# A change to a kernel

A Trainium2 kernel in raw Bass. Each change is traced through the code before it is run; then its result is given, and at the end why.

## The inputs

The reference program's inputs, by name, type and shape:

~~~text
L0_attn_x: float32 [4, 1024, 256]
L0_attn_mask: bool [512, 512]
L0_attn_Wq: float32 [256, 256]
L0_attn_Wk: float32 [256, 256]
L0_attn_Wv: float32 [256, 256]
L0_attn_Wout: float32 [256, 256]
L0_ffn_gate_w: float32 [10, 256]
L0_ffn_gate_b: float32 [10]
L0_ffn_expert_w: float32 [8, 256, 256]
L0_ffn_expert_b: float32 [8, 256]
L1_attn_Wq: float32 [256, 256]
L1_attn_Wk: float32 [16, 256]
L1_attn_Wv: float32 [16, 256]
L1_ffn_w_freq_real: float32 [256, 256]
L1_ffn_w_freq_imag: float32 [256, 256]
L1_ffn_bias: float32 [256]
~~~

## The kernel

This version passes the check below. Parts that the changes do not touch are left out, as marked.

~~~python
from contextlib import ExitStack
import numpy as np
import concourse.bass as bass
from concourse import mybir
F32 = mybir.dt.float32
BF16 = mybir.dt.bfloat16
U32 = mybir.dt.uint32
ALU = mybir.AluOpType
ACT = mybir.ActivationFunctionType
AX = mybir.AxisListType
P = 128
B, S, D, H = 4, 1024, 256, 16
DH = D // H
KC = D // P
TILES = B * S // P
CHUNK = 4
CHUNKS = TILES // CHUNK
CT = CHUNK * P
HG = 4
GROUPS = B * H // HG
GF = HG * DH
HALVES = 2 * GROUPS
HQ = S // 2
KT = S // P
# ... lines 25 to 29 left out
VW = 32
EXPERTS, NULLS = 8, 2
GATES = EXPERTS + NULLS
EPS = 1e-5
SCALE = DH ** -0.5
SCRATCH = 9216
def ge(engine, semaphore, value):
    if isinstance(value, int) and value <= 0:
        return
    engine.wait_ge(semaphore, value)
def ge_bare(engine, semaphore, value):
# ... lines 41 to 47 stand in the diff
    def then(self, instruction, bare=False):
        instruction.then_inc(self.semaphore, 1)
        self.count += 1
        (ge_bare if bare else ge)(self.engine, self.semaphore, self.base + self.count)
def chunk_loop(engine, body, first, last=CHUNKS - 1, chain=None, per_chunk=0):
    lead, loops = 1, (CHUNKS - 4) // 2
    for c in range(first, lead):
        body(0, c)
    before = chain.count if chain else 0
    with engine.Fori(0, loops) as J:
        if chain:
            chain.base, chain.count = J * (2 * per_chunk), before
        body(J, lead)
        body(J, lead + 1)
        assert not chain or chain.count == before + 2 * per_chunk, (chain.count, before)
    if chain:
        chain.base = (loops - 1) * 2 * per_chunk
    for c in range(lead + 2 * loops, last + 1):
        body(0, c)
def on(J, u, by=0):
    return not isinstance(J, int) or 0 <= u + by < CHUNKS
class Memory:
    def __init__(self, nc, ctx):
        def sb(name, shape, dt=F32):
            return ctx.enter_context(nc.sbuf_tensor(name, shape, dt))
# ... lines 73 to 75 left out
        self.mean = sb("mean_first", [P, TILES])
        self.rstd = sb("rstd_first", [P, TILES])
# ... lines 78 to 80 left out
        self.scratch = sb("scratch", [P, SCRATCH])
# ... lines 82 to 93 left out
        self.bias = sb("bias_sb", [1, D])
# ... lines 95 to 97 left out
        self.minus_half = sb("minus_half", [P, CHUNK])
        self.minus_one = sb("minus_one", [P, CHUNK])
        self.ones = sb("ones_row", [1, P])
        self.psum = ctx.enter_context(nc.psum_tensor("psum", [P, 8, 512], F32))
class Loads:
    def __init__(self, nc, ctx):
        def sem(name):
            return ctx.enter_context(nc.semaphore(name))
# ... lines 106 to 111 left out
def setup(nc, m, io, loads):
    with ExitStack() as ctx:
        block = ctx.enter_context(nc.Block())
        @block.sync
        def _(sp):
            for c in range(2):
                load_x(sp, m, io, c, loads.x_first[c])
# ... lines 119 to 125 left out
        def _(dve):
            dve.memset(m.eps[:, :], EPS)
            dve.memset(m.minus_half[:, :], -0.5)
            dve.memset(m.minus_one[:, :], -1.0)
            dve.memset(m.ones[:, :], 1.0)
def load_x(sp, m, io, c, semaphore):
    x_view = io["x"].rearrange("(t p) d -> p t d", p=P)
    sp.dma_start(m.x[:, c * CHUNK:(c + 1) * CHUNK, :], x_view[:, c * CHUNK:(c + 1) * CHUNK, :]).then_inc(semaphore, 16)
def load_later_weights(sp, m, io, loads):
    for dst, name in zip(dft_views(m), ("dft_cos", "dft_sin", "dft_minus_cos", "w_real", "w_imag")):
        sp.dma_start(dst, chunked(io[name])).then_inc(loads.dft, 16)
        loads.n_dft += 16
    rest = [(m.gate_b[:, :], io["gate_b"]), (m.bias[:, :], io["bias"]),
# ... lines 139 to 143 left out
    for dst, src in rest:
        sp.dma_start(dst, src).then_inc(loads.rest, 16)
        loads.n_rest += 16
class Stacks:
    EARLY_HALVES, EARLY_GROUPS = 3, 2
    def __init__(self, nc, ctx, m, layer, q_dram, k_dram):
        self.m, self.shared, self.q_dram, self.k_dram = m, layer == 1, q_dram, k_dram
        self.q_loaded = [ctx.enter_context(nc.semaphore(f"q_loaded{i}_{layer}")) for i in range(4)]
        self.k_loaded = [ctx.enter_context(nc.semaphore(f"k_loaded{i}_{layer}")) for i in range(2)]
    def of_group(self, dram, g):
        b, hg = g // (GROUPS // B), g % (GROUPS // B)
        return dram[bass.ds(b, 1), :, bass.ds(hg * GF, GF), :].rearrange("o s (h d) t -> d (o s) h t", h=HG)
    def load_q(self, sp, J, r):
        slot, qh = r % 4, r % 2
        src = self.of_group(self.q_dram, 2 * J + r // 2)[:, :, :, qh * HQ:(qh + 1) * HQ]
        for j, part in enumerate(Q_PARTS):
            sp.dma_start(self.m.q_stack[j * DH:(j + 1) * DH, slot, :, :],
                         src[:, part, :, :]).then_inc(self.q_loaded[slot], 16)
    def load_k(self, sp, J, r):
        slot = r % 2
        if self.shared:
            b = (2 * J + r) // (GROUPS // B)
            src = self.k_dram[bass.ds(b, 1), :, :, :].rearrange("o s (h d) t -> d (o s) h t", h=1)
        else:
            src = self.of_group(self.k_dram, 2 * J + r)
        for j, part in enumerate(K_PARTS):
            one = src[:, part, :, :]
            if self.shared:
                one = one.to_broadcast([DH, HG, S])
            sp.dma_start(self.m.k_stack[j * DH:(j + 1) * DH, slot, :, :], one).then_inc(self.k_loaded[slot], 16)
def dft_views(m):
    flat = m.z[:, :, :, :].rearrange("p g t n -> p (g t n)")
    W = KC * D
    return [flat[:, i * W:(i + 1) * W].rearrange("p (c n) -> p c n", c=KC) for i in range(7)]
def projection(nc, m, layer, stacks, io, loads=None):
# ... lines 179 to 184 left out
    with ExitStack() as ctx:
        def sem(name):
            return ctx.enter_context(nc.semaphore(f"{name}_{layer}"))
        stats_ready, rstd_ready, xln_ready = sem("stats_ready"), sem("rstd_ready"), sem("xln_ready")
        xt_full, xt_ready = sem("xt_full"), sem("xt_ready")
# ... lines 190 to 195 left out
        stored = [sem("q_stored"), sem("k_stored")]
# ... lines 197 to 199 left out
        W = CHUNK * D
        xln = [cut(i * W, W).rearrange("p (t d) -> p t d", t=CHUNK) for i in range(2)]
# ... lines 202 to 206 left out
        mv = ctx.enter_context(nc.sbuf_tensor(f"mv_{layer}", [P, 2, CHUNK, 2], F32))
        var = ctx.enter_context(nc.sbuf_tensor(f"var_{layer}", [P, CHUNK], F32))
        rstd = ctx.enter_context(nc.sbuf_tensor(f"rstd_{layer}", [P, 2, CHUNK], F32))
        blocks, rows = (KC, KB), (P, KR)
        banks = (Q_BANK, K_BANK)
        def in_psum(i):
            return m.psum[0:rows[i], banks[i]:banks[i] + blocks[i], :]
        def at(J, u):
            return 2 * J + u, u % 2, J + u // 2, u % 2
        block = ctx.enter_context(nc.Block())
        @block.sync
        def _(sp):
            def body(J, u):
# ... lines 220 to 232 stand in the diff
                    sp.wait_ge(low[i], c + 1)
                    dst = dram[bass.ds(b, 1), :, :, qh * CT:(qh + 1) * CT]
                    if i == 1 and shared:
                        sp.dma_start(dst.rearrange("o s r t -> r (o s) t"),
                                     parts[i][0:KR, :, 0, :]).then_inc(stored[i], 16)
                    else:
                        sp.dma_start(dst.rearrange("o s (c r) t -> r (o s c) t", r=P),
                                     parts[i][:, :, :, :].rearrange("p s c t -> p (s c) t")).then_inc(stored[i], 16)
            if loads:
                for c in range(2, CHUNKS):
                    load_x(sp, m, io, c, loads.x_rest)
                load_later_weights(sp, m, io, loads)
            chunk_loop(sp, body, 0)
            sp.wait_ge(stored[0], 16 * CHUNKS)
            sp.wait_ge(stored[1], 16 * CHUNKS)
            if loads:
                sp.wait_ge(loads.rest, loads.n_rest)
        @block.gpsimd
        def _(pool):
            chain = Chain(pool, pool_steps)
            def body(J, u):
# ... lines 254 to 257 left out
                chain.then(pool.tensor_tensor(var[:, :], mv[:, nxt, :, 1], m.eps[:, :], ALU.add))
                pool.tensor_tensor(rstd[:, nxt, :], var[:, :], m.minus_half[:, :], ALU.pow).then_inc(rstd_ready, 1)
            chunk_loop(pool, body, -2, chain=chain, per_chunk=1)
# ... lines 261 to 267 left out
        def _(dve):
            chain = Chain(dve, dve_steps)
            def body(J, u):
                c = 2 * J + u
                if on(J, u, 1):
                    nxt = (u + 1) % 2
                    dve.wait_ge(rstd_ready, c + 2)
                    ge(dve, xt_ready, c)
                    for t in range(CHUNK):
                        ins = dve.tensor_scalar(xln[nxt][:, t, :], m.x[:, bass.ds((c + 1) * CHUNK + t, 1), :],
                                                mv[:, nxt, t, 0:1], rstd[:, nxt, t:t + 1], ALU.subtract, ALU.mult)
                    ins.then_inc(xln_ready, 1)
                    if not shared:
                        dve.tensor_copy(m.mean[:, bass.ds((c + 1) * CHUNK, CHUNK)], mv[:, nxt, :, 0])
                        dve.tensor_copy(m.rstd[:, bass.ds((c + 1) * CHUNK, CHUNK)], rstd[:, nxt, :])
                if on(J, u, 2):
                    if loads and isinstance(J, int):
                        sem, n = (loads.x_first[c + 2], 16) if c + 2 < 2 else (loads.x_rest, 16 * (CHUNKS - 2))
                        dve.wait_ge(sem, n)
                    if loads and not isinstance(J, int):
                        dve.wait_ge(loads.x_rest, 16 * (CHUNKS - 2))
                    for t in range(CHUNK):
                        ins = dve.bn_stats(bn[:, t, :], m.x[:, bass.ds((c + 2) * CHUNK + t, 1), :])
                    chain.then(ins, bare=True)
                    for t in range(CHUNK):
                        ins = dve.bn_aggr(mv[:, u % 2, t, :], bn[:, t, :])
# ... lines 294 to 296 left out
                for i in range(2):
                    r = slice(0, rows[i])
                    dve.wait_ge(high[i], c + 1)
                    dve.tensor_tensor(rests[i][r, 0:blocks[i], :], in_psum(i), parts[i][r, 0, 0:blocks[i], :],
                                      ALU.subtract).then_inc(rest[i], 1)
                    dve.wait_ge(middle[i], c + 1)
                    dve.tensor_tensor(parts[i][r, 2, 0:blocks[i], :], rests[i][r, 0:blocks[i], :],
                                      parts[i][r, 1, 0:blocks[i], :], ALU.subtract).then_inc(low[i], 1)
            chunk_loop(dve, body, -2, chain=chain, per_chunk=1)
        @block.scalar
        def _(act):
            def take_high(i, c):
                act.wait_ge(full[i], c + 1)
                ge(act, stored[i], 16 * c)
# ... lines 311 to 316 left out
            def body(J, u):
# ... lines 318 to 322 left out
                if on(J, u, 1):
                    act.wait_ge(xt_full, c + 2)
                    ge(act, v_full, c)
# ... lines 326 to 331 left out
                if shared:
                    dst = m.v[:, bass.ds(b * (GROUPS // B), 1), qh * CHUNK:(qh + 1) * CHUNK, 0:DH]
                    act.copy(dst.rearrange("p o t n -> p (o t) n"), v_new[:, :, 0:DH]).then_inc(v_copied, 1)
                    return
                for hg in range(GROUPS // B):
                    dst = m.v[:, bass.ds(b * (GROUPS // B) + hg, 1), qh * CHUNK:(qh + 1) * CHUNK, :]
                    ins = act.copy(dst.rearrange("p o t n -> p (o t) n"), v_new[:, :, hg * GF:(hg + 1) * GF])
                ins.then_inc(v_copied, 1)
            chunk_loop(act, body, -1)
        @block.tensor
        def _(pe):
            def body(J, u):
                c, par, _, _ = at(J, u)
                nxt = (u + 1) % 2
                if on(J, u):
                    pe.wait_ge(xt_ready, c + 1)
                    for i, w in enumerate((wq, wk)):
                        ge(pe, rest[i], c)
# ... lines 350 to 355 left out
                if on(J, u, 1):
                    pe.wait_ge(xln_ready, c + 2)
                    ge(pe, xt_ready, c + 1)
                    for t in range(CHUNK):
                        for k in range(KC):
                            ins = pe.transpose(m.psum[:, XT_BANK + k, t * P:(t + 1) * P],
                                               xln[nxt][:, t, k * P:(k + 1) * P], m.ident[:, :])
                    ins.then_inc(xt_full, 1)
                if not on(J, u):
                    return
                ge(pe, v_copied, c)
# ... lines 367 to 374 left out
            chunk_loop(pe, body, -1)
def attention(nc, m, layer, stacks, loads=None):
    shared = layer == 1
    S_BANK, ST_BANK, ST_BANKS, PV_BANK = 0, 4, 3, 7
    P_SLOTS = 4
    UNITS = HG * QT
    with ExitStack() as ctx:
        def sem(name):
            return ctx.enter_context(nc.semaphore(f"{name}_{layer}"))
# ... lines 384 to 415 left out
        def fold_copies(act):
            for i, (dst, scale) in enumerate(((a_t, 1.0 / D), (nb_t, 1.0 / D), (m.fold[:, :, :], 1.0))):
                act.wait_ge(transforms, i + 1)
                act.activation(dst, m.psum[:, FOLD_BANKS[i], :].rearrange("p (c n) -> p c n", c=KC), ACT.Copy,
                               scale=scale).then_inc(scaled if i < 2 else folded, 1)
# ... lines 421 to 442 left out
        def loop(engine, period, chain=None, per_period=0):
            for n in range(FIRST, LOOP_FROM):
                period(0, n)
            before = chain.count if chain else 0
            with engine.Fori(0, LOOPS) as J:
                if chain:
                    chain.base, chain.count = J * (PER * per_period), before
                for r in range(LOOP_FROM, LOOP_FROM + PER):
                    period(J, r)
                assert not chain or chain.count == before + PER * per_period
            if chain:
                chain.base = (LOOPS - 1) * PER * per_period
            for n in range(LOOP_FROM + PER * LOOPS, LAST + 1):
                period(0, n)
# ... lines 457 to 464 left out
        def _(sp):
            def period(J, r):
# ... lines 467 to 469 left out
                if not static or stacks.EARLY_HALVES <= n + 3 < HALVES:
                    stacks.load_q(sp, J, r + 3)
                if r % 2 == 0 and (not static or (n >= 2 and n // 2 + 1 < GROUPS)):
                    stacks.load_k(sp, J, r // 2 + 1)
                if not static or 0 <= n + 1 < HALVES:
                    nxt = (r + 1) % 2
                    sp.wait_ge(parts_ready, n + 2)
                    for s in range(PARTS):
                        dst = m.q_stack[ROWS + s:ROWS + s + 1, (r + 1) % 4, :, :]
                        sp.dma_start(dst.rearrange("o h (t q) -> o (h t) q", q=P),
                                     max_parts[:, nxt, s, :]).then_inc(max_loaded[nxt], 16)
            loop(sp, period)
        @block.gpsimd
        def _(pool):
            def v_copy(J, r):
                ge(pool, pv_done, (2 * J + r - 1) * 2 * KT)
                if shared:
                    b = (2 * J + r) // (GROUPS // B)
                    src = m.v[:, bass.ds(b * (GROUPS // B), 1), :, 0:DH].rearrange("p o t (h d) -> p (o t) h d", h=1)
                    src = src.to_broadcast([P, KT, HG, DH])
                else:
                    src = m.v[:, bass.ds(2 * J + r, 1), :, :].rearrange("p o t (h d) -> p (o t) h d", h=HG)
                pool.tensor_copy(m.v_group[:, r % 2, :, :, 0:DH], src).then_inc(v_ready, 1)
# ... lines 493 to 498 left out
        def _(pe):
            def item(J, r, kind, unit, index, slot, half_r, last_unit_in_front=False):
                ge(pe, item_done, index if kind == "max" and last_unit_in_front else index - 1)
# ... lines 502 to 519 left out
            def pv(J, r, s):
                n = PER * J + r
                pe.wait_ge(exp_done, n * (KT * HG) + HG * (s + 1))
                if s == 0:
                    pe.wait_ge(v_ready, n // 2 + 1 if isinstance(J, int) else 2 * J + r // 2 + 1)
                    ge(pe, zt_ready, n)
# ... lines 526 to 530 left out
            def st(J, r, s, h):
# ... lines 532 to 537 left out
                last = i - ST_BANKS if i >= ST_BANKS else {0: -2, 1: -1, 2: -3}[i]
                ge(pe, exp_done, n * (KT * HG) + last + 1)
# ... lines 540 to 568 left out
            loop(pe, period)
        @block.scalar
        def _(act):
            if loads:
                fold_copies(act)
            def take_out(J, r):
                n = PER * J + r
                act.wait_ge(pv_done, n * KT)
                if not (isinstance(J, int) and n - 3 < 0):
                    act.wait_ge(item_done, start_of(J, r) - 2 * FULL + out_item(LOOP_FROM) + 1
                                if not isinstance(J, int) else starts[n - 2] + out_item(n - 2) + 1)
                act.copy(zt[(r - 1) % 2], m.psum[:, PV_BANK, :]).then_inc(zt_ready, 1)
            def period(J, r):
# ... lines 582 to 586 left out
                for s in range(KT):
                    ge(act, pv_done, n * KT + s - P_SLOTS + 1)
                    for h in range(HG):
                        i = s * HG + h
                        act.wait_ge(st_full, n * (KT * HG) + i + 1)
                        act.activation(probs[s % P_SLOTS][:, h, :], m.psum[:, ST_BANK + i % ST_BANKS, :], ACT.Exp,
                                       scale=SCALE).then_inc(exp_done, 1)
                        if s == 1 and h == 0 and r - 1 >= 0:
                            take_out(J, r)
            loop(act, period)
        @block.vector
        def _(dve):
            chain = Chain(dve, dve_steps)
            def period(J, r):
                for s, kind, unit, index, slot in ring(J, r):
# ... lines 602 to 607 left out
                    elif kind == "max":
                        par = (r + 1) % 2
                        n = PER * J + r
                        ge(dve, max_loaded[par], 48 * (2 * J + (r + 1) // 2))
                        row = banks[0:UNITS, 0, 0:P]
                        chain.then(dve.tensor_copy(max_parts[:, par, 0, :], row))
                        ins = dve.tensor_tensor(max_rest[:, :], row, max_parts[:, par, 0, :], ALU.subtract)
                        ins.then_inc(item_done, 1)
                        dve.wait_ge(item_done, index + 1)
                        chain.then(dve.tensor_copy(max_parts[:, par, 1, :], max_rest[:, :]))
                        dve.tensor_tensor(max_parts[:, par, 2, :], max_rest[:, :], max_parts[:, par, 1, :],
                                          ALU.subtract).then_inc(parts_ready, 1)
                    else:
                        sums = banks[:, 0, :].rearrange("p (g w) -> p g w", w=VW)
                        par = (r - 1) % 2
                        chain.then(dve.reciprocal(inverse[:, par, :], sums[:, :, DH]))
                        qh = (r - 1) % 2
                        g = 2 * J + (r - 1) // 2
                        dst = m.z[:, bass.ds(g, 1), qh * QT:(qh + 1) * QT, :].rearrange(
                            "p o t (h d) -> p (o t h) d", d=DH)
                        inv = inverse[:, par, :].rearrange("p (g o) -> p g o", o=1).to_broadcast([P, UNITS, DH])
                        dve.tensor_tensor(dst, sums[:, :, 0:DH], inv, ALU.mult).then_inc(item_done, 1)
            loop(dve, period, chain, 3)
def mixture(nc, m):
    ZT_BANK, U_BANK, XT_BANK, GATE_BANK, E_BANK = 0, 1, 2, 3, 4
    PAIRS = TILES // 2
    SETS = EXPERTS // 2
    W = 2 * D
    GATE_STEP = 16
    with ExitStack() as ctx:
        def sem(name):
            return ctx.enter_context(nc.semaphore(f"mix_{name}"))
        zs_ready, zt_full, zt_ready, u_full, u_ready = (
            sem("zs_ready"), sem("zt_full"), sem("zt_ready"), sem("u_full"), sem("u_ready"))
        u_stats, u_rstd, x1_stats, x1_rstd = sem("u_stats"), sem("u_rstd"), sem("x1_stats"), sem("x1_rstd")
        xln_ready, xt_full, xt_ready = sem("xln_ready"), sem("xt_full"), sem("xt_ready")
        gate_full, shifted, exps_ready, weights_ready = (
# ... lines 645 to 651 stand in the diff
            return m.scratch[:, start * W:(start + 1) * W].rearrange("p (t d) -> p t d", t=2)
        def by_chunk(start):
# ... lines 654 to 667 stand in the diff
        index, real, kept, share = (sb(name, [P, 2, 2]) for name in ("index", "real", "kept", "share"))
        total = sb("total", [P, 2])
        picks = sb("picks", [P, 2, 2, EXPERTS])
        weights = sb("weights", [P, 2, 2, EXPERTS])
        wt = sb("wt", [EXPERTS, 2, 2, P])
        def over(ap, n):
            return ap.rearrange("p (a o) -> p a o", o=1).to_broadcast([ap.shape[0], ap.shape[1], n])
        def loop(engine, body, chain=None, per_pair=0):
            first, lead, loops = -3, 2, (PAIRS - 6) // 2
            for p in range(first, lead):
                body(0, p)
            before = chain.count if chain else 0
            with engine.Fori(lead // 2, lead // 2 + loops) as J:
                if chain:
                    chain.base, chain.count = (J - lead // 2) * (2 * per_pair), before
                body(J, 0)
                body(J, 1)
                assert not chain or chain.count == before + 2 * per_pair, (chain.count, before)
            if chain:
                chain.base = (loops - 1) * 2 * per_pair
            for p in range(lead + 2 * loops, PAIRS + 1):
                body(0, p)
        def on(J, r, by):
            return not isinstance(J, int) or 0 <= r + by < PAIRS
        block = ctx.enter_context(nc.Block())
        @block.gpsimd
        def _(pool):
# ... lines 695 to 702 stand in the diff
                    take_rstd(1, y_stats, y_rstd, p)
                if on(J, r, 3):
                    pair = p + 3
                    b, qt = pair // (KT // 2), pair % (KT // 2) * 2
                    ge(pool, zt_full, pair - 1)
                    for t in range(2):
                        src = m.z[:, bass.ds(b * (GROUPS // B), GROUPS // B), bass.ds(qt + t, 1), :]
                        ins = pool.tensor_copy(zs[(r + 3) % 2][:, t, :].rearrange("p (g n) -> p g n", g=GROUPS // B),
                                               src.rearrange("p g o n -> p g (o n)"))
                    ins.then_inc(zs_ready, 1)
# ... lines 713 to 719 stand in the diff
                for s in sets:
                    use = 2 * SETS * p + SETS * t + s
                    ge(pe, set_read, use - SETS + 1)
                    for half in range(2):
                        for k in range(KC):
                            ins = pe.matmul(m.psum[:, E_BANK + s, half * D:(half + 1) * D], xt[par][:, k, t, :],
                                            m.expert_w[:, k, 2 * s + half, :], start=(k == 0), stop=(k == KC - 1))
                    ins.then_inc(set_full, 1)
            def turn(bank, src):
                for k in range(KC):
                    for t in range(2):
                        ins = pe.transpose(m.psum[:, bank, (2 * k + t) * P:(2 * k + t + 1) * P],
                                           src[:, t, k * P:(k + 1) * P], m.ident[:, :])
                return ins
            def body(J, r):
                p, par, nxt = 2 * J + r, r % 2, (r + 1) % 2
                if on(J, r, 1):
                    pe.wait_ge(xln_ready, p + 2)
                    ge(pe, bias_ready, p + 1)
                    turn(XT_BANK, xln[nxt]).then_inc(xt_full, 1)
                if on(J, r, 2):
                    pe.wait_ge(zs_ready, p + 3)
                    ge(pe, zt_ready, p + 2)
# ... lines 743 to 745 left out
                if on(J, r, 1):
                    pe.wait_ge(xt_ready, p + 2)
                    ge(pe, wt_ready, p + 1)
# ... lines 749 to 753 left out
                if on(J, r, 2):
                    pe.wait_ge(zt_ready, p + 3)
                    ge(pe, u_ready, p + 2)
# ... lines 757 to 771 left out
                    experts(p, par, 1, range(2, 3))
                if on(J, r, 1):
                    pe.wait_ge(wt_ready, p + 2)
                    for t in range(2):
                        ins = pe.matmul(m.psum[:, XT_BANK, t * D:(t + 1) * D], wt[:, nxt, t, :], m.expert_b[:, :],
                                        start=True, stop=True)
                    ins.then_inc(bias_full, 1)
                if on(J, r, 0):
                    experts(p, par, 1, range(3, SETS))
            loop(pe, body)
        @block.scalar
# ... lines 783 to 790 stand in the diff
                    act.copy(flat(xt[nxt]), m.psum[:, XT_BANK, :]).then_inc(xt_ready, 1)
                if on(J, r, 2):
                    act.wait_ge(zt_full, p + 3)
                    ge(act, u_full, p + 1)
                    act.copy(flat(zt[par]), m.psum[:, ZT_BANK, :]).then_inc(zt_ready, 1)
# ... lines 796 to 808 stand in the diff
            chain = Chain(dve, dve_steps)
            step = chain.then
            def x_pair(pair):
                return m.x[:, bass.ds(2 * pair, 2), :]
            def statistics(k, src, done):
                dve.bn_stats(bn[k][:, 0, :], src(0))
# ... lines 815 to 825 stand in the diff
                gate_b = m.gate_b[:, :].rearrange("p (o n) -> p o n", o=1).to_broadcast([P, 2, GATES])
                step(dve.tensor_tensor(logits[:, :, :], new, gate_b, ALU.add), bare=True)
                dve.max(top_logits[:, 0, :], logits[:, 0, :])
                step(dve.max(top_logits[:, 1, :], logits[:, 1, :]))
                dve.tensor_tensor(logits[:, :, :], logits[:, :, :], over(top_logits[:, :, 0], GATES),
                                  ALU.subtract).then_inc(shifted, 1)
            def gate_weights(p, nxt):
                dve.wait_ge(exps_ready, p + 2)
                step(dve.tensor_reduce(exps_sum[:, :], exps[:, :, :], AX.X, ALU.add))
                step(dve.reciprocal(inverse[:, :], exps_sum[:, :]))
                step(dve.tensor_tensor(gates[:, :, :], exps[:, :, :], over(inverse[:, :], GATES), ALU.mult), bare=True)
                dve.max(top[:, 0, :], gates[:, 0, :])
                step(dve.max(top[:, 1, :], gates[:, 1, :]), bare=True)
                dve.max_index(where[:, 0, :], top[:, 0, :], gates[:, 0, :])
                step(dve.max_index(where[:, 1, :], top[:, 1, :], gates[:, 1, :]))
                step(dve.tensor_copy(index[:, :, :], where[:, :, 0:2]))
                step(dve.tensor_scalar(real[:, :, :], index[:, :, :], float(EXPERTS), None, ALU.is_lt))
                step(dve.tensor_tensor(kept[:, :, :], top[:, :, 0:2], real[:, :, :], ALU.mult))
                step(dve.tensor_reduce(total[:, :], kept[:, :, :], AX.X, ALU.add))
                step(dve.scalar_tensor_tensor(out=total[:, :], in0=total[:, :], scalar=0.0, in1=total[:, :],
                                              op0=ALU.is_equal, op1=ALU.add))
                step(dve.reciprocal(inverse[:, :], total[:, :]))
                step(dve.tensor_tensor(share[:, :, :], kept[:, :, :], over(inverse[:, :], 2), ALU.mult))
                picks_flat = picks[:, :, :, :].rearrange("p t j e -> p (t j) e")
                experts = m.index[:, :].rearrange("p (o e) -> p o e", o=1).to_broadcast([P, 4, EXPERTS])
                step(dve.tensor_tensor(picks_flat, experts, over(index[:, :, :].rearrange("p t j -> p (t j)"), EXPERTS),
                                       ALU.is_equal))
                step(dve.tensor_tensor(picks_flat, picks_flat, over(share[:, :, :].rearrange("p t j -> p (t j)"), EXPERTS),
                                       ALU.mult))
                dve.tensor_tensor(weights[:, nxt, :, :], picks[:, :, 0, :], picks[:, :, 1, :],
                                  ALU.add).then_inc(weights_ready, 1)
            def add_experts(p, par, t, sets):
                for s in sets:
                    use = 2 * SETS * p + SETS * t + s
                    if s == 0 and t == 0:
                        dve.wait_ge(weights_ready, p + 1)
                        dve.wait_ge(bias_ready, p + 1)
                        ge(dve, y_stats, p)
# ... lines 864 to 866 left out
                        dve.wait_ge(even_added, use)
                    start = y_bias[par] if s == 0 else even
                    dve.scalar_tensor_tensor(out=even[:, t, :], in0=bank[:, 0:D], scalar=weights[:, par, t, 2 * s:2 * s + 1],
                                             in1=start[:, t, :], op0=ALU.mult, op1=ALU.add).then_inc(even_added, 1)
                    w = weights[:, par, t, 2 * s + 1:2 * s + 2]
                    if s == 0:
                        ins = dve.tensor_scalar(odd[:, t, :], bank[:, D:], w, None, ALU.mult)
                    else:
                        dve.wait_ge(set_read, use)
                        ins = dve.scalar_tensor_tensor(out=odd[:, t, :], in0=bank[:, D:], scalar=w, in1=odd[:, t, :],
                                                       op0=ALU.mult, op1=ALU.add)
# ... lines 878 to 897 stand in the diff
                    dve.wait_ge(first_normal, p + 3)
                    dve.wait_ge(u_full, p + 3)
                    new = m.psum[:, U_BANK, :].rearrange("p (t d) -> p t d", t=2)
                    dve.tensor_tensor(u, new, first_ln, ALU.add).then_inc(u_ready, 1)
                    ge_bare(dve, u_ready, p + 3)
                    statistics(0, lambda t: u[:, t, :], u_stats)
                if now:
                    add_experts(p, par, 0, range(2, 3))
                if on(J, r, 1):
                    gate_weights(p, nxt)
# ... lines 908 to 930 stand in the diff
        def sem(name):
            return ctx.enter_context(nc.semaphore(f"spec_{name}"))
        z_stats, z_rstd, x_stats, x_rstd, y_stats, y_rstd = (
            sem("z_stats"), sem("z_rstd"), sem("x_stats"), sem("x_rstd"), sem("y_stats"), sem("y_rstd"))
        z_normal, x_added, xln_ready, xt_full, xt_ready, y_full, y_normal = (
            sem("z_normal"), sem("x_added"), sem("xln_ready"), sem("xt_full"), sem("xt_ready"), sem("y_full"),
            sem("y_normal"))
        res_ready = sem("res_ready")
        stored = [sem(f"stored{i}") for i in range(2)]
        dve_steps, pool_steps = sem("dve_steps"), sem("pool_steps")
        W = CHUNK * D
        def tiles(i):
            return m.scratch[:, i * W:(i + 1) * W].rearrange("p (t d) -> p t d", t=CHUNK)
        xln, zn, yn, res = tiles(0), tiles(1), [tiles(2), tiles(3)], [tiles(4), tiles(5)]
        xt = [m.scratch[:, (6 + i) * W:(7 + i) * W].rearrange("p (c t) -> p c t", c=KC) for i in range(2)]
        def sb(name, shape):
            return ctx.enter_context(nc.sbuf_tensor(f"spec_{name}", shape, F32))
        bn = [sb(f"bn{i}", [P, CHUNK, 6]) for i in range(3)]
        mv = [sb(f"mv{i}", [P, 2, CHUNK, 2]) for i in range(3)]
        var = [sb(f"var{i}", [P, CHUNK]) for i in range(3)]
        minus_mean = [sb(f"minus_mean{i}", [P, CHUNK]) for i in range(3)]
        rstd = [sb(f"rstd{i}", [P, 2, CHUNK]) for i in range(3)]
        shift = [sb(f"shift{i}", [P, 2, CHUNK]) for i in range(3)]
        FIRST, LAST = -3, CHUNKS
        block = ctx.enter_context(nc.Block())
        @block.gpsimd
        def _(pool):
            chain = Chain(pool, pool_steps)
            def take_rstd(k, par, stats, ready, count):
                pool.wait_ge(stats, count)
                ge(pool, ready, count - 1)
                pool.tensor_tensor(minus_mean[k][:, :], mv[k][:, par, :, 0], m.minus_one[:, :], ALU.mult)
                chain.then(pool.tensor_tensor(var[k][:, :], mv[k][:, par, :, 1], m.eps[:, :], ALU.add))
                chain.then(pool.tensor_tensor(rstd[k][:, par, :], var[k][:, :], m.minus_half[:, :], ALU.pow))
                pool.tensor_tensor(shift[k][:, par, :], minus_mean[k][:, :], rstd[k][:, par, :],
                                   ALU.mult).then_inc(ready, 1)
            def body(J, u):
# ... lines 968 to 972 left out
                if on(J, u, 0):
                    take_rstd(2, u % 2, y_stats, y_rstd, c + 1)
                if on(J, u, -1):
                    old = (u + 1) % 2
                    pool.wait_ge(y_normal, c)
                    ge(pool, stored[old], 16 * (J + (u - 1) // 2))
                    pool.tensor_tensor(res[old], m.x[:, bass.ds((c - 1) * CHUNK, CHUNK), :], yn[old],
                                       ALU.add).then_inc(res_ready, 1)
            chunk_loop(pool, body, FIRST, LAST, chain, 6)
        @block.tensor
        def _(pe):
            def body(J, u):
                c = 2 * J + u
                if on(J, u):
                    pe.wait_ge(xt_ready, c + 1)
                    ge(pe, y_normal, c - 1)
                    for t in range(CHUNK):
# ... lines 990 to 993 left out
                        ins = pe.matmul(dst, m.ones[:, :], m.bias[:, :], start=False, stop=True)
                    ins.then_inc(y_full, 1)
                if on(J, u, 1):
                    pe.wait_ge(xln_ready, c + 2)
                    ge(pe, xt_ready, c + 1)
                    for t in range(CHUNK):
                        for k in range(KC):
                            ins = pe.transpose(m.psum[:, XT_BANK + k, t * P:(t + 1) * P],
                                               xln[:, t, k * P:(k + 1) * P], m.ident[:, :])
                    ins.then_inc(xt_full, 1)
            chunk_loop(pe, body, FIRST, LAST)
        @block.scalar
        def _(act):
            def normalise(k, par, out, src):
                for t in range(CHUNK):
                    ins = act.activation(out(t), src(t), ACT.Identity, scale=rstd[k][:, par, t:t + 1],
                                         bias=shift[k][:, par, t:t + 1])
                return ins
            def by_group(ap):
                return ap.rearrange("p (g n) -> p g n", g=GROUPS // B)
            def body(J, u):
                c = 2 * J + u
                if on(J, u, 1):
                    act.wait_ge(x_rstd, c + 2)
                    ge(act, xt_full, c + 1)
                    normalise(1, (u + 1) % 2, lambda t: xln[:, t, :],
                              lambda t: m.x[:, bass.ds((c + 1) * CHUNK + t, 1), :].rearrange("p o d -> p (o d)")
                              ).then_inc(xln_ready, 1)
                if on(J, u, 3):
                    b, qt = J + (u + 3) // 2, (u + 3) % 2 * CHUNK
                    act.wait_ge(z_rstd, c + 4)
                    ge(act, x_added, c + 3)
                    normalise(0, (u + 1) % 2, lambda t: by_group(zn[:, t, :]),
                              lambda t: m.z[:, bass.ds(b * (GROUPS // B), GROUPS // B), qt + t, :]
                              ).then_inc(z_normal, 1)
                if on(J, u, 1):
                    act.wait_ge(xt_full, c + 2)
                    ge(act, y_full, c)
                    act.copy(xt[(u + 1) % 2], m.psum[:, XT_BANK:XT_BANK + 2, :]).then_inc(xt_ready, 1)
                if on(J, u, 0):
                    act.wait_ge(y_rstd, c + 1)
                    ge(act, res_ready, c - 1)
                    bank = Y_BANK + 2 * (u % 2)
                    normalise(2, u % 2, lambda t: yn[u % 2][:, t, :],
                              lambda t: m.psum[:, bank + t // 2, (t % 2) * D:(t % 2 + 1) * D]).then_inc(y_normal, 1)
            chunk_loop(act, body, FIRST, LAST)
        @block.vector
        def _(dve):
            chain = Chain(dve, dve_steps)
            def statistics(k, par, src, done):
                for t in range(CHUNK):
                    ins = dve.bn_stats(bn[k][:, t, :], src(t))
                chain.then(ins, bare=True)
                for t in range(CHUNK):
                    ins = dve.bn_aggr(mv[k][:, par, t, :], bn[k][:, t, :])
                ins.then_inc(done, 1)
            def body(J, u):
                c = 2 * J + u
                if on(J, u, 2):
                    dve.wait_ge(z_normal, c + 3)
                    x_chunk = m.x[:, bass.ds((c + 2) * CHUNK, CHUNK), :]
                    dve.tensor_tensor(x_chunk, x_chunk, zn, ALU.add).then_inc(x_added, 1)
                    ge_bare(dve, x_added, c + 3)
                    statistics(1, u % 2, lambda t: m.x[:, bass.ds((c + 2) * CHUNK + t, 1), :], x_stats)
                if on(J, u, 3):
                    b, qt = J + (u + 3) // 2, (u + 3) % 2 * CHUNK
                    statistics(0, (u + 1) % 2,
                               lambda t: m.z[:, bass.ds(b * (GROUPS // B), GROUPS // B), qt + t, :], z_stats)
                if on(J, u, 0):
                    bank = Y_BANK + 2 * (u % 2)
                    if not on(J, u, 2):
                        ge(dve, y_stats, c)
                    ge_bare(dve, y_full, c + 1)
                    statistics(2, u % 2, lambda t: m.psum[:, bank + t // 2, (t % 2) * D:(t % 2 + 1) * D], y_stats)
            chunk_loop(dve, body, FIRST, LAST, chain, 3)
        @block.sync
        def _(sp):
            out_view = out.rearrange("(c t p) d -> c p t d", p=P, t=CHUNK)
            def body(J, u):
# ... lines 1073 to 1075 left out
                sp.wait_ge(res_ready, c)
                sp.dma_start(out_view[bass.ds(c - 1, 1), :, :, :].rearrange("o p t d -> p (o t) d"),
                             res[old]).then_inc(stored[old], 16)
            chunk_loop(sp, body, FIRST, LAST)
            for i in range(2):
                sp.wait_ge(stored[i], 16 * CHUNKS // 2)
def build(nc, io, out):
    q_dram = [nc.dram_tensor(f"q_parts{i}", [B, PARTS, D, S], BF16).ap() for i in range(2)]
    k_dram = [nc.dram_tensor("k_parts0", [B, PARTS, D, S], BF16).ap(),
# ... lines 1085 to 1131 left out
~~~

## The check

Each version is built for the chip and then run in the instruction-level simulator with its race detector on. The run must end, and the outputs must be finite and agree with the reference within bounds. A version can fail by a data race, a semaphore race, a deadlock, NaN or inf, wrong values, a read of memory that it has not written, or a refusal by the build. The simulator fills memory that was never written with NaN and refuses most reads of bytes that still belong to an earlier tile.

## Change 1, to the kernel above

~~~diff
--- before.py
+++ after.py
@@ -41,7 +41,7 @@
     if not isinstance(value, int):
         engine.lower_val(value)
         engine.wait_ge(semaphore, 1)
-    engine.wait_ge(semaphore, value)
+    ge(engine, semaphore, value)
 class Chain:
     def __init__(self, engine, semaphore):
         self.engine, self.semaphore, self.base, self.count = engine, semaphore, 0, 0
@@ -220,13 +220,13 @@
                 if not on(J, u):
                     return
                 c, _, b, qh = at(J, u)
-                if isinstance(c, int) and c == CHUNKS - 2:
+                if isinstance(c, int) and c == CHUNKS - 3:
                     for i in range(2):
-                        sp.wait_ge(stored[i], 16 * (CHUNKS - 2))
+                        sp.wait_ge(stored[i], 16 * (CHUNKS - 3))
                     stacks.load_q(sp, 0, 0)
                     for g in range(stacks.EARLY_GROUPS):
                         stacks.load_k(sp, 0, g)
-                if isinstance(c, int) and c == CHUNKS - 1:
+                if isinstance(c, int) and c == CHUNKS - 2:
                     for half in range(1, stacks.EARLY_HALVES):
                         stacks.load_q(sp, 0, half)
                 for i, dram in enumerate((stacks.q_dram, stacks.k_dram)):
@@ -645,7 +645,8 @@
             sem("gate_full"), sem("shifted"), sem("exps_ready"), sem("weights_ready"))
         wt_full, wt_ready, bias_full, bias_ready = sem("wt_full"), sem("wt_ready"), sem("bias_full"), sem("bias_ready")
         set_full, set_read, even_added = sem("set_full"), sem("set_read"), sem("even_added")
-        first_normal = sem("first_normal")
+        first_shift, first_normal, u_normal, u_added, y_normal, y_added = (
+            sem("first_shift"), sem("first_normal"), sem("u_normal"), sem("u_added"), sem("y_normal"), sem("y_added"))
         y_stats, y_rstd = sem("y_stats"), sem("y_rstd")
         dve_steps, pool_steps = sem("dve_steps"), sem("pool_steps")
         def by_tile(start):
@@ -654,14 +655,16 @@
             return m.scratch[:, start * W:(start + 1) * W].rearrange("p (c t q) -> p c t q", c=KC, t=2)
         zs, xln = [by_tile(0), by_tile(1)], [by_tile(2), by_tile(3)]
         zt, xt = [by_chunk(4), by_chunk(5)], [by_chunk(6), by_chunk(7)]
-        u, normal, first_ln, even, odd, y = (by_tile(i) for i in range(8, 14))
-        y_bias = [by_tile(14), by_tile(15)]
+        u, un, first_ln, even, odd, y = (by_tile(i) for i in range(8, 14))
+        y_bias, yn = [by_tile(14), by_tile(15)], by_tile(16)
         def sb(name, shape, dt=F32):
             return ctx.enter_context(nc.sbuf_tensor(f"mix_{name}", shape, dt))
         bn = [sb(f"bn{i}", [P, 2, 6]) for i in range(3)]
         mv = [sb(f"mv{i}", [P, 2, 2]) for i in range(3)]
         var = [sb(f"var{i}", [P, 2]) for i in range(3)]
         rstd = [sb(f"rstd{i}", [P, 2]) for i in range(3)]
+        minus_mean = [sb(f"minus_mean{i}", [P, 2]) for i in range(3)]
+        shift = [sb(f"shift{i}", [P, 2]) for i in range(3)]
         logits, top_logits = sb("logits", [P, 2, GATES]), sb("top_logits", [P, 2, 8])
         exps, exps_sum, inverse = sb("exps", [P, 2, GATES]), sb("exps_sum", [P, 2]), sb("inverse", [P, 2])
         gates, top, where = sb("gates", [P, 2, GATES]), sb("top", [P, 2, 8]), sb("where", [P, 2, 8], U32)
@@ -695,8 +698,11 @@
             chain = Chain(pool, pool_steps)
             def take_rstd(k, stats, ready, count):
                 pool.wait_ge(stats, count)
+                ge(pool, ready, count - 1)
+                pool.tensor_tensor(minus_mean[k][:, :], mv[k][:, :, 0], m.minus_one[:, 0:2], ALU.mult)
                 chain.then(pool.tensor_tensor(var[k][:, :], mv[k][:, :, 1], m.eps[:, 0:2], ALU.add))
-                pool.tensor_tensor(rstd[k][:, :], var[k][:, :], m.minus_half[:, 0:2], ALU.pow).then_inc(ready, 1)
+                chain.then(pool.tensor_tensor(rstd[k][:, :], var[k][:, :], m.minus_half[:, 0:2], ALU.pow))
+                pool.tensor_tensor(shift[k][:, :], minus_mean[k][:, :], rstd[k][:, :], ALU.mult).then_inc(ready, 1)
             def body(J, r):
                 p = 2 * J + r
                 if on(J, r, -1):
@@ -713,7 +719,11 @@
                 if on(J, r, 2):
                     take_rstd(0, u_stats, u_rstd, p + 3)
                     take_rstd(2, x1_stats, x1_rstd, p + 3)
-            loop(pool, body, chain, 3)
+                if on(J, r, -1):
+                    pool.wait_ge(y_normal, p)
+                    last = m.x[:, bass.ds(2 * (p - 1), 2), :]
+                    pool.tensor_tensor(last, last, yn, ALU.add).then_inc(y_added, 1)
+            loop(pool, body, chain, 6)
         @block.tensor
         def _(pe):
             def experts(p, par, t, sets):
@@ -783,8 +793,26 @@
         def _(act):
             def flat(ap):
                 return ap.rearrange("p a b c -> p (a b c)") if len(ap.shape) == 4 else ap.rearrange("p a b -> p (a b)")
+            def normalise(k, out, src):
+                for t in range(2):
+                    ins = act.activation(out[:, t, :], src(t), ACT.Identity, scale=rstd[k][:, t:t + 1],
+                                         bias=shift[k][:, t:t + 1])
+                return ins
+            def x_tile(tile):
+                return m.x[:, bass.ds(tile, 1), :].rearrange("p o d -> p (o d)")
             def body(J, r):
                 p, par, nxt = 2 * J + r, r % 2, (r + 1) % 2
+                if on(J, r, 2):
+                    ge_bare(act, u_ready, p + 2)
+                    for t in range(2):
+                        tile = 2 * p + 4 + t
+                        ins = act.activation(first_ln[:, t, :], x_tile(tile), ACT.Identity,
+                                             scale=m.rstd[:, bass.ds(tile, 1)], bias=m.mean[:, bass.ds(tile, 1)])
+                    ins.then_inc(first_normal, 1)
+                if on(J, r, -1):
+                    act.wait_ge(y_rstd, p)
+                    ge(act, y_added, p - 1)
+                    normalise(1, yn, lambda t: y[:, t, :]).then_inc(y_normal, 1)
                 if on(J, r, 1):
                     act.wait_ge(xt_full, p + 2)
                     ge(act, set_full, 2 * SETS * p)
@@ -796,13 +824,24 @@
                 if on(J, r, 1):
                     act.wait_ge(shifted, p + 2)
                     act.activation(exps[:, :, :], logits[:, :, :], ACT.Exp).then_inc(exps_ready, 1)
+                if on(J, r, 2):
+                    act.wait_ge(u_rstd, p + 3)
+                    ge(act, u_added, p + 2)
+                    normalise(0, un, lambda t: u[:, t, :]).then_inc(u_normal, 1)
+                if on(J, r, 1):
                     act.wait_ge(wt_full, p + 2)
                     ge(act, bias_full, p)
                     act.copy(wt[:, nxt, :, :].rearrange("e t q -> e (t q)"),
                              m.psum[0:EXPERTS, GATE_BANK, P:3 * P]).then_inc(wt_ready, 1)
+                if on(J, r, 2):
+                    ge_bare(act, x1_rstd, p + 3)
+                    ge(act, xt_full, p + 1)
+                    normalise(2, xln[par], lambda t: x_tile(2 * p + 4 + t)).then_inc(xln_ready, 1)
+                if on(J, r, 1):
                     act.wait_ge(bias_full, p + 2)
                     ge(act, set_read, 2 * SETS * p)
                     act.copy(flat(y_bias[nxt]), m.psum[:, XT_BANK, :]).then_inc(bias_ready, 1)
+            act.wait_ge(first_shift, 1)
             loop(act, body)
         @block.vector
         def _(dve):
@@ -815,11 +854,6 @@
                 step(dve.bn_stats(bn[k][:, 1, :], src(1)), bare=True)
                 dve.bn_aggr(mv[k][:, 0, :], bn[k][:, 0, :])
                 dve.bn_aggr(mv[k][:, 1, :], bn[k][:, 1, :]).then_inc(done, 1)
-            def normalise(k, out, src):
-                for t in range(2):
-                    ins = dve.tensor_scalar(out[:, t, :], src(t), mv[k][:, t, 0:1], rstd[k][:, t:t + 1],
-                                            ALU.subtract, ALU.mult)
-                return ins
             def gate_logits(p):
                 dve.wait_ge(gate_full, p + 2)
                 new = m.psum[:, GATE_BANK, 0:2 * GATE_STEP].rearrange("p (t n) -> p t n", t=2)[:, :, 0:GATES]
@@ -878,20 +912,9 @@
                     ins.then_inc(set_read, 1)
             def body(J, r):
                 p, par, nxt = 2 * J + r, r % 2, (r + 1) % 2
-                now, ahead, last = on(J, r, 0), on(J, r, 2), on(J, r, -1)
-                if ahead:
-                    for t in range(2):
-                        tile = 2 * p + 4 + t
-                        ins = dve.tensor_scalar(first_ln[:, t, :], m.x[:, bass.ds(tile, 1), :],
-                                                m.mean[:, bass.ds(tile, 1)], m.rstd[:, bass.ds(tile, 1)],
-                                                ALU.subtract, ALU.mult)
-                    ins.then_inc(first_normal, 1)
+                now, ahead = on(J, r, 0), on(J, r, 2)
                 if now:
                     add_experts(p, par, 0, range(0, 2))
-                if last:
-                    dve.wait_ge(y_rstd, p)
-                    step(normalise(1, normal, lambda t: y[:, t, :]))
-                    step(dve.tensor_tensor(x_pair(p - 1), x_pair(p - 1), normal, ALU.add))
                 if on(J, r, 1):
                     gate_logits(p)
                 if ahead:
@@ -908,23 +931,22 @@
                 if now:
                     add_experts(p, par, 0, range(3, SETS))
                 if ahead:
-                    dve.wait_ge(u_rstd, p + 3)
-                    step(normalise(0, normal, lambda t: u[:, t, :]))
-                    step(dve.tensor_tensor(x_pair(p + 2), x_pair(p + 2), normal, ALU.add), bare=True)
+                    dve.wait_ge(u_normal, p + 3)
+                    dve.tensor_tensor(x_pair(p + 2), x_pair(p + 2), un, ALU.add).then_inc(u_added, 1)
+                    ge_bare(dve, u_added, p + 3)
                     statistics(2, lambda t: m.x[:, bass.ds(2 * p + 4 + t, 1), :], x1_stats)
                 if now:
                     add_experts(p, par, 1, range(0, 2))
-                if ahead:
-                    dve.wait_ge(x1_rstd, p + 3)
-                    ge(dve, xt_full, p + 1)
-                    normalise(2, xln[par], lambda t: m.x[:, bass.ds(2 * p + 4 + t, 1), :]).then_inc(xln_ready, 1)
                 if now:
                     add_experts(p, par, 1, range(2, SETS))
                     dve.wait_ge(set_read, 2 * SETS * (p + 1))
                     dve.wait_ge(even_added, 2 * SETS * (p + 1))
+                    ge(dve, y_normal, p)
                     step(dve.tensor_tensor(y, even, odd, ALU.add), bare=True)
                     statistics(1, lambda t: y[:, t, :], y_stats)
-            loop(dve, body, chain, 24)
+            dve.scalar_tensor_tensor(out=m.mean[:, :], in0=m.mean[:, :], scalar=-1.0, in1=m.rstd[:, :],
+                                     op0=ALU.mult, op1=ALU.mult).then_inc(first_shift, 1)
+            loop(dve, body, chain, 20)
 def spectral(nc, m, out):
     XT_BANK, Y_BANK = 0, 4
     with ExitStack() as ctx:
~~~

### Trace

1. Inventory in diff order.
 - `ge_bare`: the final wait goes through `ge`, so an integer value at or below 0 emits nothing.
 - Projection `sync`: early `load_q`/`load_k` move from chunks 6 and 7 to 5 and 6; the `stored` threshold becomes 16*5.
 - Mixture names: `first_shift`, `u_normal`, `u_added`, `y_normal`, `y_added`; `normal` becomes `un`; `yn` is slot 16; `minus_mean` and `shift` are [P, 2] x 3.
 - Pool: `take_rstd` gains two operations and a chain step; `x += yn` is added; the chain constant goes 3 to 6.
 - Scalar: receives all four normalisations plus the `first_shift` wait.
 - Vector: loses them; `m.mean` becomes -mean*rstd; the constant goes 24 to 20.

2. Early loads. CHUNKS = 8, so `chunk_loop` has lead 1 and 2 trips: chunk 0 static, 1..4 in the loop, 5, 6, 7 static. Is `c == CHUNKS - 3` still static? Yes, 5 is an int. At c = 5, sp has issued stores 0..4, at most 80 per `stored[i]`, and waits for exactly 80, so no later increment can stand in. `load_q(sp, 0, 0)` and `load_k` for groups 0 and 1 read batch 0 (GROUPS // B = 4), which is chunks 0 and 1. Halves 1 and 2 at c = 6 are groups 0 and 1, also batch 0. The data exists. The declaration of the stacks is left out; the loads overlapped chunks 6 and 7 already.

3. Space and shapes. W = 512 and SCRATCH = 9216 gives 18 slots; slot 16 ends at 8704. `u`, `un`, ..., `y` take 8..13, `y_bias` 14 and 15. No overlap. The six small tensors hold 8 bytes per partition each. `m.minus_one[:, 0:2]` is set in `setup`.

4. Chain counts. Pool: three `take_rstd` with two steps each, 6. Vector: three `statistics` 3, `gate_logits` 2, `gate_weights` 14 (reduce, reciprocal, gates, top, where, index, real, kept, total, stt, reciprocal, share, two picks), y 1: 20. Both assertions hold.

5. `m.mean` rewrite. The vector instruction computes (mean * -1) * rstd in place and increments `first_shift`; scalar runs `act.wait_ge(first_shift, 1)` before its loop. `first_ln` is then x*rstd - mean*rstd, the old value algebraically. The printed code has no other mixture reader of `m.mean`.

6. Trips. PAIRS = 16: p = -3..1 static, J = 1..5 covers 2..11, then 12..16. At p = -2 scalar calls `ge_bare(act, u_ready, 0)`, skipped, and writes `first_ln` for pair 0, so `first_normal` = 1; vector waits for p+3 = 1. Then `u_ready` 1, `u_stats` 1, pool, `u_rstd` 1, scalar `un`, `u_normal` 1, vector add, `u_added` 1, `x1_stats` 1, `x1_rstd` 1, `xln[0]`, `xln_ready` 1. At p = -1 PE waits `xln_ready` p+2 = 1. All met.

7. Middle trip p = 4, each buffer's overwrite.
 - `first_ln` (pair 6) waits `u_ready` 6, the pair 5 consumer.
 - `u` (pair 6): its reader is now scalar; vector waited `u_normal` 6 in body 3. Closed.
 - `un`: scalar waits `u_added` 6, pair 5's add.
 - `yn` (pair 3): waits `y_added` 3, pair 2's add.
 - `y` (pair 4): `ge(dve, y_normal, p)` = 4, pair 3's read.
 - `xln[0]` (pair 6): waits `xt_full` 5, pair 4's transposes.

8. Removed waits. Vector no longer waits `x1_rstd`; may `statistics(2)` overwrite `mv[2]` under pool's read? At p = 4 `gate_logits` has waited `gate_full` 6, which needs xt of pair 5, hence `xln_ready` 6, hence scalar's wait on `x1_rstd` 6. That count is on pool's last operation, `shift`, after both mv reads. The same path protects `rstd[2]` and `shift[2]` from pool's next write. At p = -1 `gate_full` 1 does it for pair 0. For k = 0 the `u_normal` wait serves; for k = 1 the `y_normal` wait precedes `statistics(1)`. The `y_rstd` wait is covered there too.

9. Pool's own order. `minus_mean` carries no increment, and `shift` reads it. Two chained waits on later pool operations stand between; each Q7 core takes its share in order, so they cover `minus_mean` too. `ge(pool, ready, count - 1)` guards the next overwrite.

10. `m.x`. Scalar's first read of pair 6 finishes before vector's add, since vector waited `first_normal` 7. Scalar's second read follows `x1_rstd` 7, behind the add. Pool's `x += yn` on pair 3 follows `y_normal` 4, which descends from y of pair 3, its experts and its `xln`, so every earlier reader of that pair is done. Concurrent vector work is on pair 6, other bytes.

11. Is there a cycle? Scalar body order: `first_ln`, `yn`, xt, zt, exps, `un`, wt, `xln`, `y_bias`. `un` needs vector's u step, which needs `first_ln`, zt and `gate_full` (xt), all in front. Vector's `gate_weights` needs exps, in front of `un`. `wt` needs `weights_ready`, which vector gives before it waits `u_normal`. PE's experts t = 1, set 2 wants `set_read` 8p+3, read before that wait; set 3 wants 8p+4, likewise. `xln` needs `x1_stats`, after `un` only. `y_bias` needs `bias_full`, behind wt. Vector's `y_normal` p was served early in the same scalar body. Pool's trailing `y_normal` wait stands after all three of its rstd jobs. PE lines 757 to 771 are left out, but its printed tail fits. No cycle appears.

12. Last trip p = 16: pool takes `y_stats` 16, scalar waits `y_rstd` 16 and `y_added` 15, pool waits `y_normal` 16 and adds pair 15. Vector does nothing. The last `y_added` has no explicit waiter; the block end separates it from the next phase.

13. Operand legality. ACTIVATE takes scale and bias as [128, 1] pointer operands; here both are fp32 in SBUF. For `first_ln` they sit at register-held offsets: `m.rstd[:, bass.ds(tile, 1)]`. The Trainium skill does not say whether such offsets are excluded, so this stays a residual doubt. Pool touches SBUF only. No PSUM access is new; existing bank handshakes keep their waits.

14. Weighing. No fault was found. The riskiest access is `statistics(2)` overwriting `mv[2]` without a direct `x1_rstd` wait, closed by `dve.wait_ge(gate_full, p + 2)`. Residual risks are the dynamic scale and bias on scalar and the hidden PE order. The forecast is a pass.

Verdict before the run: it passes the check (chance of passing: 85 in 100).

### Result

The version passed the check.

## Why change 1 passed

A near version failed with a data race:

~~~text
RaceCondition: Single-core race (core 0)
WRITE(scratch) without proper synchronization with prior op READ(scratch) which is Activation instruction #1340, but this WRITE is only synchronized with Activation instructions through #1339.
Prior Instruction I-5765 : ACT Activation wait:S[mix_y_added]>=14 out=[dt.float32@scratch_set+8192:[[9216, 128], [1, 256]]] in=[dt.float32@scratch_set+6656:[[9216, 128], [1, 256]], dt.float32@mix_shift1_set:[[2, 128], [1, 1]], dt.float32@mix_rstd1_set:[[2, 128], [1, 1]], 0] func=ActivationFunctionType.Identity 
[cut]
~~~

From that version to this one:

~~~diff
--- before.py
+++ after.py
@@ -942,4 +942,5 @@
                     dve.wait_ge(set_read, 2 * SETS * (p + 1))
                     dve.wait_ge(even_added, 2 * SETS * (p + 1))
+                    ge(dve, y_normal, p)
                     step(dve.tensor_tensor(y, even, odd, ALU.add), bare=True)
                     statistics(1, lambda t: y[:, t, :], y_stats)
~~~

The easiest place to break is the reuse of the single `y` buffer. Vector still reads `y` for its statistics, but the last reader is now scalar, in `normalise(1, yn, lambda t: y[:, t, :])`, one body after it is written. The rule comes from the code: the overwrite must wait for that read, and `ge(dve, y_normal, p)` does so.

The near version lacks only this line. Its message names a read at 6656 = 13*512, slot 13, `y`, with output at 8192 = 16*512, `yn`. `mix_y_added` >= 14 is `p - 1` at p = 15, so the read is of pair 14, and the unordered write is likely `y` for pair 15.

Earlier bodies are shielded indirectly. Up to p = 13, vector waits `u_normal` p+3, which scalar gives after its `yn` work. At p = 14 it waits `exps_ready` 16, again after it. At p = 15 neither wait is emitted; the last scalar signal that reaches vector is likely `bias_ready` 16 from body 14, matching "only synchronized with Activation instructions through #1339". With the line, vector waits for `y_normal` 15, the increment on the second of the two activations that read pair 14; the message names the first.

Before the change, vector read `y` itself behind `dve.wait_ge(y_rstd, p)`.

On a chip. No chip run of this version is shown, and a pass in the simulator leaves that open.

The trace in hindsight. The forecast was right. Step 7 decided it: `ge(dve, y_normal, p)` with "= 4, pair 3's read" is the line whose absence races. The middle trip p = 4 does not show why the line matters, since `u_normal` 7 also orders that body; only p = 15 depends on it. Step 14 ranked `mv[2]` as the riskiest access, while the near run points to `y`. Step 8 rested on left-out tensor lines for the link from `xt` to `gate_full`, and step 11 on the hidden order there. The pass settles step 13's doubt about register-held scale and bias offsets for build and simulator only, and the deadlock doubt for the simulated run.

To carry over. When a buffer's reader moves to another engine in a software pipeline, check its overwrite in the drain trips, where the conditional waits that ordered it by accident are no longer emitted.
